# A change to a kernel

A Trainium2 kernel in raw Bass. Each change is traced through the code before it is run; then its result is given, and at the end why.

## The kernel

This version passes the check below. Parts that the changes do not touch are left out, as marked.

~~~python
from contextlib import ExitStack
import concourse.bass as bass
from concourse import mybir
F32 = mybir.dt.float32
F32R = mybir.dt.float32r
BF16 = mybir.dt.bfloat16
I32 = mybir.dt.int32
ALU = mybir.AluOpType
ACT = mybir.ActivationFunctionType
AX = mybir.AxisListType
P = 128
N = 1354
T = -(-N // P)
NP = T * P
CW = 512
C = -(-N // CW)
E = 8
H0 = 256
M0 = H0 // P
H1 = 341
M1 = -(-H1 // P)
K = 3
NONE = 1.0e30
SIGN = -(1 << 31)
PARTS = 3
def rows(t):
    return min(P, N - t * P)
def width(c):
    return min(CW, N - c * CW)
def cols(c):
    return slice(c * CW, c * CW + width(c))
def tiles(c):
    return range(c * CW // P, min(T, (c + 1) * CW // P))
# ... lines 34 to 38 left out
RING1 = 5
PIECES = C * T
def beside(c, i):
# ... lines 42 to 67 left out
    return plan.get(i, [])
LN_ORDER = [(0, c) for c in range(C)] + [(1, 0)]
# ... lines 70 to 75 stand in the diff
    with ExitStack() as ctx:
        def sb(name, shape, dt=F32):
# ... lines 78 to 90 stand in the diff
                        used += n
                assert used <= bytes_, (slot, used, bytes_)
            sb(slot, [P, bytes_ // 4])
            return out
        xT = sb("xT", [P, N])
        zT = sb("zT", [P, NP])
        gruw = sb("gruw", [P, 2, 3 * P])
        hTok = sb("hTok", [P, T, P])
        regL = sb("regL", [P, 6 * CW])
        regR = sb("regR", [P, 1030])
        ident = sb("ident", [P, P])
        sel6 = sb("sel6", [P, 6])
# ... lines 103 to 111 left out
        gru_c = sb("gru_c", [P, 2, 4])
# ... lines 113 to 115 left out
        dcol = sb("dcol", [P, T])
# ... lines 117 to 121 left out
        g16 = sb("g16", [P, 4, 16], F32R)
        rs = sb("rs", [P, 2, 4])
# ... lines 124 to 147 stand in the diff
            [("hW", [P, T, K * P], F32)],
        ])
        (w_ring, masks, eplus) = place("slotE", N * 4, [
            [("w_ring", [P, 2, CW], F32)],
            [("masks", [P, 2, N], BF16)],
            [("eplus", [P, N], F32)],
        ])
        xc_ring = regL[:, 0:2 * CW].rearrange("p (r n) -> p r n", r=2)
# ... lines 156 to 163 stand in the diff
        rank = regR[:, 0:2 * 4 * E * E].rearrange("p (i n) -> p i n", i=2)
        u = regR[:, 512:512 + T * 6].rearrange("p (t j) -> p t j", t=T)
        ur = regR[:, 580:580 + T * 6].rearrange("p (t j) -> p t j", t=T)
        S = [S_a[:, 0, :], S_a[:, 1, :], hTok[:, :, :].rearrange("p t n -> p (t n)")]
        bk = [ctx.enter_context(nc.psum_tensor(f"bank{i}", [P, CW], F32)) for i in range(8)]
        B_SIDE = bk[0]
        B_GNN, B_Y0 = bk[2], bk[3]
        B_GATE = [bk[4], bk[1]]
        B_H = bk[5:8]
        B_MSG = [bk[1], bk[3], bk[4]]
# ... lines 174 to 185 stand in the diff
            x1_ready x2_ready x3_ready x4_ready
# ... lines 187 to 202 stand in the diff
                full = (T - 1) * P
                sp.dma_start(adjT[:, 0:T - 1, cols(c)],
                             adjT_d[0:full, cols(c)].rearrange("(t p) n -> p t n", p=P)).then_inc(s[f"adjT_in{c}"], 16)
                sp.dma_start(adjT[0:N - full, T - 1, cols(c)], adjT_d[full:N, cols(c)]).then_inc(s[f"adjT_in{c}"], 16)
            sp.dma_start(xT[:, :], xT_d).then_inc(s["x_in"], 16)
            sp.dma_start(Wl0[:, :], W_d).then_inc(s["wts0_in"], 16)
            sp.dma_start(rowW[0:1, 0:P], B_d).then_inc(s["wts0_in"], 16)
            sp.dma_start(rowW[0:1, P:P + E], bg_d).then_inc(s["wts0_in"], 16)
            sp.dma_start(rowW[0:1, P + E:P + 2 * E], bias_d).then_inc(s["wts0_in"], 16)
# ... lines 212 to 223 left out
            sp.dma_start(ga[:, :], ga_d).then_inc(s["gat_in"], 16)
            for n, (bi, bh) in enumerate([(ebih_d, ebhh_d), (nbih_d, nbhh_d)]):
                sp.dma_start(gru_b[:, n, 0, :], bi).then_inc(s["gru_in"], 16)
                sp.dma_start(gru_b[:, n, 1, :], bh).then_inc(s["gru_in"], 16)
            sp.dma_start(gruw[:, 0, :], eWih_d).then_inc(s["gru_in"], 16)
            sp.dma_start(gruw[:, 1, :], eWhh_d).then_inc(s["gru_in"], 16)
            sp.wait_ge(s["x2_ready"], C)
            sp.wait_ge(s["hw_ps"], T)
            for t in range(T):
                sp.dma_start(adjR[0:rows(t), t, :], adj_d[t * P:t * P + rows(t), :]).then_inc(s[f"adjR_in{t // 4}"], 16)
# ... lines 234 to 242 stand in the diff
                sp.dma_start(w2s[0:r, :, m, :], w2_d[m * P:m * P + r, :, :]).then_inc(s["w2_in"], 16)
            sp.wait_ge(s["gat_mm"], K * C)
            sp.dma_start(rw[:, :], rw_d).then_inc(s["rw_in"], 16)
            for c in range(C):
                sp.wait_ge(s["x4_ready"], c + 1)
                sp.dma_start(out_d[:, cols(c)], xT[:, cols(c)]).then_inc(s["out_done"], 16)
            sp.wait_ge(s["out_done"], 16 * C)
        @block.gpsimd
        def _(pool):
# ... lines 252 to 274 left out
            for t in range(T):
                r = rows(t)
                blk = adjR[0:r, t, t * P:t * P + r]
                pool.wait_ge(s["dcol_set"], t + 1)
# ... lines 279 to 285 stand in the diff
        CONSTS = 2 + 2 + PARTS
        @block.scalar
        def _(act):
            def ln_square(l, c):
                n, w = LN_AT[l, c], width(c)
                at(act, "ln_xc", n + 1)
                at(act, "ln_z", n - 1)
                nc.scalar.activation(y_ring[:, n % 2, 0:w], xc_ring[:, n % 2, 0:w], ACT.Square).then_inc(s["ln_sq"], 1)
            def ln_rsqrt(l, c):
                n, w = LN_AT[l, c], width(c)
                at(act, "ln_var", n + 1)
                nc.scalar.activation(v_ring[:, n % 2, 0:w], ln_bank(l, c)[:, 0:w], ACT.Ln, bias=eps[:, 0:1]).then_inc(s["ln_log"], 1)
                at(act, "ln_log", n + 1)
                nc.scalar.activation(y_ring[:, n % 2, 0:w], v_ring[:, n % 2, 0:w], ACT.Exp, scale=-0.5).then_inc(s["ln_y0"], 1)
# ... lines 300 to 332 left out
            def router_exp(n):
                at(act, "route_d", n + 1)
                k = len(tiles(n % C)) * E
                nc.scalar.activation(rt[:, 1, 0:k], rt[:, 0, 0:k], ACT.Exp).then_inc(s["route_e"], 1)
            def side(task):
                kind = task[0]
                if kind == "sens":
                    first_reciprocal(task[1] + 2)
                    sensitivity(task[1] + 1)
                elif kind == "center":
                    ln_square(*task[1:])
                elif kind == "var":
                    ln_rsqrt(*task[1:])
                elif kind == "route":
                    router_exp(task[1])
                elif kind == "htok":
                    h_tokens(task[1])
                elif kind == "hw":
                    head_products(task[1])
# ... lines 352 to 371 left out
            for q in range(TILES0):
# ... lines 373 to 376 left out
                nc.scalar.activation(hr_ring[:, q % RING0, 0:w], B_H[q % 3][:, 0:w], ACT.Relu,
                                     bias=b1c[:, e * M0 + m:e * M0 + m + 1]).then_inc(s["h_relu"], 1)
                for task in beside(c, q % (E * M0)):
                    side(task)
            side(("center", 2, C - 1))
            side(("var", 2, C - 1))
            side(("htok", C - 1))
# ... lines 384 to 429 stand in the diff
                if g < K * T:
                    r = rows(g % T)
                    at(act, "s_set", g + 1)
                    row = S[g % 3][0:r, 0:N]
                    nc.scalar.activation(row, row, ACT.Exp, bias=lowest[0:r, g:g + 1], scale=-1.0,
                                         accum_out=den[0:r, g:g + 1]).then_inc(s["p_set"], 1)
                if g >= 2:
# ... lines 437 to 443 stand in the diff
                        if t % 4 == 0 and v == 0:
                            at(act, "gat_mm", k * C + c - 1)
                        nb = min(4, T - 4 * v)
# ... lines 447 to 474 stand in the diff
            def take_side(name, count):
                at(pe, *side_free[0])
                side_free[0] = (name, count)
# ... lines 478 to 505 left out
            def route(n):
                l, c = divmod(n, C)
                at(pe, "ln_z", LN_AT[2 * l + 1, c] + 1)
                take_side("logits_read", n + 1)
                for i, t in enumerate(tiles(c)):
                    o = B_SIDE[:, i * E:(i + 1) * E]
                    mm = nc.tensor.matmul(o, zT[:, t * P:(t + 1) * P], (Wg, rw)[l][:, :], start=True, stop=(l == 1))
                    if l == 0:
                        mm = nc.tensor.matmul(o, one[0:1, 0:1].to_broadcast([1, P]), rowW[0:1, P:P + E], start=False, stop=True)
                mm.then_inc(s["logits_ps"], 1)
                at(pe, "gates_set", n + 1)
                take_side("gt_set", n + 1)
                for i, t in enumerate(tiles(c)):
                    mm = nc.tensor.transpose(B_SIDE[0:16, i * P:(i + 1) * P], g16[:, i, :].bitcast(F32), ident[:, :])
                mm.then_inc(s["gt_ps"], 1)
            def h_tokens(c):
                at(pe, "ln_z", LN_AT[2, c] + 1)
                take_side("htok_set", c + 1)
                for i, t in enumerate(tiles(c)):
                    mm = nc.tensor.transpose(B_SIDE[:, i * P:(i + 1) * P], zT[:, t * P:(t + 1) * P], ident[:, :])
# ... lines 526 to 530 left out
            def side(task):
                kind = task[0]
                if kind == "piece":
                    piece(task[1])
                elif kind == "mean":
                    ln_mean(*task[1:])
                elif kind == "var":
                    ln_var(*task[1:])
                elif kind == "route":
                    route(task[1])
                elif kind == "htok":
                    h_tokens(task[1])
                elif kind == "hw":
                    head_products(task[1])
# ... lines 545 to 607 left out
            def neighbours(j):
# ... lines 609 to 620 left out
                for c in range(C):
                    mm = nc.tensor.matmul(B_E18[c][0:18, 0:width(c)], u18[0:r, j, 0, :], masks[0:r, j % 2, cols(c)],
# ... lines 623 to 637 left out
            nc.tensor.matmul(B_SIDE[0:1, 0:1], negtot[:, 0:1], one[:, 0:1], start=True, stop=True).then_inc(s["neg_ps"], 1)
            at(pe, "flag_set", 1)
            any_negative = pe.value_load(flag[0:1, 0:1], min_val=0, max_val=1)
            at(pe, "e18_set", C)
            with pe.If(any_negative == 1):
                for j in range(T):
                    r = rows(j)
                    at(pe, "nmask_set", j + 1)
                    for c in range(C):
                        mm = nc.tensor.matmul(B_E18[c][0:18, 0:width(c)], u18[0:r, j, 1, :], masks[0:r, j % 2, cols(c)],
# ... lines 648 to 692 stand in the diff
                    at(pe, "q_set", h + 1)
                    for v in range(3):
                        at(pe, "tr_set", 3 * (h - 1) + v + 1)
                        for i in range(min(4, T - 4 * v)):
# ... lines 697 to 727 stand in the diff
                r, w = min(P, H1 - m * P), width(c)
                first = e == 0 and m == 0
# ... lines 730 to 732 left out
                nc.tensor.matmul(B_Y1[:, 0:w], w2s[0:r, e, m, :], m1_ring[0:r, q % RING1, 0:w], start=first,
                                 stop=(e == E - 1 and m == M1 - 1)).then_inc(s["y1_mm"], 1)
            for q in range(TILES1):
                c, e, m = q // (E * M1), q // M1 % E, q % M1
                r, w = min(P, H1 - m * P), width(c)
                if m == 0:
                    at(pe, "s_gated", (q // M1 - 1) * M1)
                    nc.tensor.matmul(B_GATE[q // M1 % 2][:, 0:w], sel16[:, e:e + 1].to_broadcast([16, P]), GT1[:, c, 0:w],
                                     start=True, stop=True).then_inc(s["gate1_ps"], 1)
                    if c == 0:
                        at(pe, "w13_lo", e + 1)
# ... lines 744 to 748 left out
                exact(B_H1[q % 2][0:r, 0:w], (w13hi[:, e, 0, f], w13lo[:, e, 0, f]), x, True, True).then_inc(s["h1_ps"], 1)
                at(pe, "m_set", q - 1)
# ... lines 751 to 756 stand in the diff
        def _(dve):
            def ln_center(l, c):
# ... lines 759 to 761 left out
                nc.vector.tensor_tensor(xc_ring[:, n % 2, 0:w], xT[:, cols(c)], ln_bank(l, c)[:, 0:w], ALU.subtract).then_inc(s["ln_xc"], 1)
# ... lines 763 to 810 left out
            def link(ins):
                step[0] += 1
                ins.then_inc(s["route_step"], 1)
                dve.wait_ge(s["route_step"], step[0])
# ... lines 815 to 859 left out
                nc.vector.tensor_copy(gt, B_SIDE[0:16, 0:k * P]).then_inc(s["gt_set"], 1)
            usw = [u18[:, :, sg, :].rearrange("p t (r j) -> p t r j", r=PARTS) for sg in range(2)]
            def split_u(c):
                a, b = c * 4, c * 4 + len(tiles(c))
                at(dve, "hw_set", 2 * b)
                for part in range(PARTS):
                    src = (u if part == 0 else ur)[:, a:b, :]
                    link(nc.vector.tensor_copy(usw[0][:, a:b, part, :], src))
                    if part + 1 < PARTS:
                        link(nc.vector.tensor_tensor(ur[:, a:b, :], src, usw[0][:, a:b, part, :], ALU.subtract))
                for half in range(2):
                    nc.vector.tensor_copy(usw[1][:, a:b, :, half * K:(half + 1) * K],
                                          usw[0][:, a:b, :, (1 - half) * K:(2 - half) * K]).then_inc(s["u18_set"], 1)
            def positive(j):
                r = rows(j)
                at(dve, "mask_used", j - 1)
                at(dve, "offdiag_set", j + 1)
                if j == 0:
                    at(dve, "gnn_mm", PIECES)
                nc.vector.tensor_scalar(masks[0:r, j % 2, :], adjT[0:r, j, :], 0.0, None, ALU.is_gt).then_inc(s["mask_set"], 1)
# ... lines 880 to 900 left out
            nc.vector.tensor_copy(sel16[:, :], sel16f[:, :]).then_inc(s["sel16_set"], 1)
# ... lines 902 to 933 left out
            for q in range(TILES0):
# ... lines 935 to 939 left out
                nc.vector.tensor_tensor(hr, hr, B_GATE[q // M0 % 2][:, 0:w], ALU.mult).then_inc(s["h_gated"], 1)
                if c and q % (E * M0) == 0:
                    x2(c - 1)
                for task in beside(c, q % (E * M0)):
# ... lines 944 to 983 stand in the diff
            any_negative = dve.value_load(flag[0:1, 0:1], min_val=0, max_val=1)
            with dve.If(any_negative == 1):
                for j in range(T):
                    r = rows(j)
                    at(dve, "nmask_used", j - 1)
                    nc.vector.tensor_scalar(masks[0:r, j % 2, :], adjT[0:r, j, :], 0.0, None, ALU.is_lt).then_inc(s["nmask_set"], 1)
                for c in range(C):
# ... lines 991 to 1031 stand in the diff
                with dve.If(any_negative == 1):
                    n = 8 * g
                    for i in range(2):
# ... lines 1035 to 1045 left out
                dve.sem_inc(s["s_set"], 1)
            def attend(g):
                t = g % T
                r = rows(t)
                at(dve, "p_set", g + 1)
                nc.vector.reciprocal(rden[0:r, g:g + 1], den[0:r, g:g + 1]).then_inc(s["rden_set"], 1)
                at(dve, "rden_set", g + 1)
# ... lines 1053 to 1080 stand in the diff
                sg = s1_ring[0:r, q % 4, 0:w]
                at(dve, "gate1_ps", q // M1 + 1)
                at(dve, "s_silu", q + 1)
                nc.vector.tensor_tensor(sg, sg, B_GATE[q // M1 % 2][0:r, 0:w], ALU.mult).then_inc(s["s_gated"], 1)
                at(dve, "s_gated", q + 1)
# ... lines 1086 to 1091 stand in the diff
            at(dve, "y1_mm", TILES1)
            nc.vector.tensor_tensor(xT[:, cols(C - 1)], xT[:, cols(C - 1)], B_Y1[:, 0:width(C - 1)], ALU.add).then_inc(s["x4_ready"], 1)
def kernel(**inputs):
# ... lines 1095 to 1132 left out
    for name, a in laid.items():
        a = _np.ascontiguousarray(a)
        arrays[f"in_{name}"] = a
        args.append(nc.dram_tensor(f"in_{name}", a.shape, _mybir.dt.from_np(a.dtype), kind="ExternalInput").ap())
    args.append(nc.dram_tensor("outT", (128, 1354), _mybir.dt.float32, kind="ExternalOutput").ap())
# ... lines 1138 to 1140 left out
~~~

## The check

Each version is built for the chip and then run in the instruction-level simulator with its race detector on. The run must end, and the outputs must be finite and agree with the reference within bounds. A version can fail by a data race, a semaphore race, a deadlock, NaN or inf, wrong values, a read of memory that it has not written, or a refusal by the build. The simulator fills memory that was never written with NaN and refuses most reads of bytes that still belong to an earlier tile.

## Change 1, to the kernel above

~~~diff
--- before.py
+++ after.py
@@ -70,6 +70,32 @@
 LN_ORDER += [x[1:] for c in range(C) for i in range(E * M0) for x in beside(c, i) if x[0] == "mean"]
 LN_ORDER += [(2, C - 1)] + [(3, c) for c in range(C)]
 LN_AT = {key: n for n, key in enumerate(LN_ORDER)}
+def attention_sums():
+    steps, waiting = [[] for _ in range(K * T + 3)], []
+    for g in range(K * T + 3):
+        if g >= 3:
+            k, t = divmod(g - 3, T)
+            if t % 4 == 3 or t == T - 1:
+                waiting += [(k, t // 4, j) for j in range(T)]
+        n = 3 if g < (K - 1) * T + 9 else 4 if g < K * T + 2 else len(waiting)
+        steps[g], waiting = waiting[:n], waiting[n:]
+    assert not waiting
+    return steps
+SUMS = attention_sums()
+def at_step(g):
+    k, t = divmod(g, T)
+    out = []
+    if k == 0 and t < 2 * C:
+        out.append(("update" if t % 2 else "gates", 0, t // 2))
+    if g == K * T:
+        out.append(("gates", 1, 0))
+    if g == K * T + 1:
+        out.append(("update", 1, 0))
+    return out
+AFTER = [("gates", 1, 1), ("update", 1, 1), ("mean", 3, 0), ("center", 3, 0), ("gates", 1, 2), ("update", 1, 2),
+         ("table",), ("mean", 3, 1), ("center", 3, 1), ("var", 3, 0), ("scale", 3, 0), ("route", C)]
+BESIDE1 = {1: [("var", 3, 1)], 2: [("scale", 3, 1)], 4: [("mean", 3, 2), ("center", 3, 2)], 6: [("var", 3, 2)],
+           7: [("scale", 3, 2)], 10: [("route", C + 1)], 14: [("route", C + 2)]}
 def build(nc, xT_d, adjT_d, adj_d, W_d, B_d, Wg_d, bg_d, bias_d, W1_d, b1_d, W2_d, b2_d,
           gW_d, gWT_d, ga_d, eWih_d, eWhh_d, ebih_d, ebhh_d, nWih_d, nWhh_d, nbih_d, nbhh_d,
           rw_d, w1_d, w3_d, w2_d, out_d):
@@ -78,13 +104,16 @@
             return ctx.enter_context(nc.sbuf_tensor(name, shape, dt))
         def sem(name):
             return ctx.enter_context(nc.semaphore(name))
+        W13_AT = T * N * 6 // 4 - E * 2 * H1
         def place(slot, bytes_, variants):
             out = []
             for variant in variants:
                 used = 0
                 with ExitStack() as inner:
                     for name, shape, dt in variant:
-                        out.append(inner.enter_context(nc.sbuf_tensor(name, shape, dt)))
+                        tensor = inner.enter_context(nc.sbuf_tensor(name, shape, dt))
+                        if not name.startswith("pad"):
+                            out.append(tensor)
                         n = 2 if dt == BF16 else 4
                         for d in shape[1:]:
                             n *= d
@@ -124,24 +153,26 @@
         negsum = sb("negsum", [P, T])
         negtot = sb("negtot", [P, 1])
         flag = sb("flag", [1, 1], I32)
-        (adjT, qT, S_a, gt_edge, gt_node, z3hi, z3lo, s1_ring, m1_ring, GT1, rw) = place("slotA", T * N * 4, [
+        RINGQ = T * CW
+        (adjT, qT, S_a, gn_d, nsT, ge, z3hi, z3lo, GT1, rw, s1_ring, m1_ring) = place("slotA", T * N * 4, [
             [("adjT", [P, T, N], F32)],
-            [("qT", [P, 2, T, CW], F32), ("S_a", [P, 2, NP], F32)],
-            [("gt_edge", [P, 6, CW], F32)],
-            [("gt_node", [P, 6, CW], F32), ("z3hi", [P, N], F32R), ("z3lo", [P, N], F32R),
-             ("s1_ring", [P, 4, CW], F32), ("m1_ring", [P, RING1, CW], F32), ("GT1", [16, C, CW], F32R),
+            [("qT", [P, 2, T, CW], F32), ("S_a", [P, 2, NP], F32), ("gn_d", [P, CW], F32)],
+            [("pad1", [P, RINGQ], F32), ("nsT", [P, N], F32), ("ge", [P, 4, CW], F32)],
+            [("pad2", [P, RINGQ], F32), ("z3hi", [P, N], F32R), ("z3lo", [P, N], F32R), ("GT1", [16, C, CW], F32R),
              ("rw", [P, E], F32)],
+            [("s1_ring", [P, 4, CW], F32), ("m1_ring", [P, RING1, CW], F32)],
         ])
         (W1hi, W1lo, W2s, zhi, zlo, a_ring, t_ring, hr_ring, msg, GT0, Wl0, Wg, wcat, gWT, b2x, b2hi, b2lo,
-         adjR, mb, w13hi, w13lo, w2s, padX, w13) = place("slotB", T * N * 6, [
+         adjR, mb, gn, w13hi, w13lo, w2s, w13) = place("slotB", T * N * 6, [
             [("W1hi", [P, E, H0], F32R), ("W1lo", [P, E, H0], F32R), ("W2s", [P, E, M0, P], F32),
              ("zhi", [P, 2, CW], F32R), ("zlo", [P, 2, CW], F32R), ("a_ring", [P, 3, CW], F32),
              ("t_ring", [P, 3, CW], F32), ("hr_ring", [P, RING0, CW], F32), ("msg", [P, T, P], F32),
              ("GT0", [16, CW], F32R), ("Wl0", [P, P], F32), ("Wg", [P, E], F32), ("wcat", [P, 3 * P + 6], F32),
              ("gWT", [P, K, P], F32), ("b2x", [16, P], F32), ("b2hi", [16, P], F32R), ("b2lo", [16, P], F32R)],
             [("adjR", [P, T, N], F32), ("mb", [P, T, N], BF16)],
-            [("w13hi", [P, E, 2, H1], F32R), ("w13lo", [P, E, 2, H1], F32R), ("w2s", [P, E, M1, P], F32),
-             ("padX", [P, T * N - 4 * E * H1 - E * M1 * P], F32), ("w13", [P, E, 2, H1], F32)],
+            [("pad3", [P, T * N], F32), ("gn", [P, 3, CW], F32)],
+            [("w13hi", [P, E, 2, H1], F32R), ("w13lo", [P, E, 2, H1], F32R), ("w2s", [P, E, M1, P], F32)],
+            [("pad4", [P, W13_AT], F32), ("w13", [P, E, 2, H1], F32)],
         ])
         (W1f, hW) = place("slotH", T * K * P * 4, [
             [("W1f", [P, E, H0], F32)],
@@ -156,8 +187,9 @@
         y_ring = regL[:, 2 * CW:4 * CW].rearrange("p (r n) -> p r n", r=2)
         v_ring = regL[:, 4 * CW:6 * CW].rearrange("p (r n) -> p r n", r=2)
         e18 = regL[0:18, 0:N]
-        nsT = regL[:, N:2 * N]
-        eminus = nsT
+        e6 = regL[0:6, 0:N]
+        eminus = regL[:, N:2 * N]
+        GRU_BUF = [[ge[:, i, :] for i in range(4)], [gn[:, i, :] for i in range(3)] + [gn_d[:, :]]]
         HALF = N // 2
         neg_row = regR[:, 0:HALF]
         neg_mask = regR[:, HALF:HALF + (HALF + 1) // 2].bitcast(BF16)
@@ -174,12 +206,13 @@
         B_NS = bk[2:5]
         B_E18 = bk[5:8]
         B_ACC = bk[1:4]
-        B_R, B_Z, B_NI, B_NH = bk[5], bk[6], bk[7], bk[4]
+        B_R, B_Z, B_NI, B_NH, B_DIAG = bk[4], bk[1], bk[0], bk[4], bk[1]
+        B_EB = [bk[0], bk[4]]
         B_H1, B_H3, B_Y1 = [bk[5], bk[6]], [bk[7], bk[3]], bk[2]
         def ln_bank(l, c):
             return B_H[c] if l == 0 else B_SIDE
         names = """x_in adjT_in0 adjT_in1 adjT_in2 adjR_in0 adjR_in1 adjR_in2 wts0_in W1_in ffn0_in gat_in gru_in node_in
-            w13_in w2_in rw_in out_done const_raw const_set zpad_set sel16_set
+            w13_in0 w13_in1 w13_in2 w13_in3 w13_in4 w13_in5 w13_in6 w13_in7 w2_in rw_in out_done const_raw const_set zpad_set sel16_set
             ln_mean ln_xc ln_sq ln_var ln_log ln_y0 ln_step ln_z z_hi z_split
             bgs_set W1_split b2_split msg_ps msg_set
             r2_log y0_set y0_sign newton_t newton_y sens_arg sens_exp w_ready gnn_mm
@@ -187,16 +220,22 @@
             logits_ps logits_read route_d route_e route_step gates_set gt_ps gt_set
             gate_ps h_ps h_relu h_gated y_mm v_ps v_set htok_ps htok_set hw_ps hw_set u_step u18_set
             offdiag_set mask_set mask_used ns_mm ns_set e18_set neg_acc neg_max neg_ps flag_set
-            nmask_set nmask_used ne18_mm ne18_set
-            eb_ps eb_fifth eb_set nb_ps nb_fifth nb_set mb_set dcol_set row_diag_set spad_set
+            nmask_set nmask_used ne18_set
+            e6_ps e6_fifth e6_set eb_ps eb_set nb_ps nb_set mb_set dcol_set row_diag_set spad_set
             s_set neg_step p_set rden_set q_set tr_ps tr_set gat_mm es_set
-            gru_ps gru_t gru_a gru_n gru_step deb_ps x_edge gru_bias
+            gru_ps gru_t gru_a gru_n diag_ps x_edge gru_bias
             w13_hi w13_lo gate1_ps h1_ps h3_ps s_silu s_gated m_set y1_mm""".split()
         s = {n: sem(n) for n in names}
         def at(eng, name, value):
             if value > 0:
                 eng.wait_ge(s[name], value)
         block = ctx.enter_context(nc.Block())
+        def mask_tiles(e):
+            return -(-(W13_AT - T * N + (e + 1) * 2 * H1) * 2 // N)
+        def hi_tiles(e):
+            return -(-(e + 1) * 2 * H1 // N)
+        def lo_tiles(e):
+            return -(-(E + e + 1) * 2 * H1 // N)
         @block.sync
         def _(sp):
             def adjT_load(c):
@@ -234,9 +273,10 @@
             sp.wait_ge(s["x_edge"], C)
             sp.dma_start(gruw[:, 0, :], nWih_d).then_inc(s["node_in"], 16)
             sp.dma_start(gruw[:, 1, :], nWhh_d).then_inc(s["node_in"], 16)
-            sp.wait_ge(s["s_set"], K * T)
-            sp.dma_start(w13[:, :, 0, :], w1_d).then_inc(s["w13_in"], 16)
-            sp.dma_start(w13[:, :, 1, :], w3_d).then_inc(s["w13_in"], 16)
+            for e in range(E):
+                sp.wait_ge(s["s_set"], (K - 1) * T + mask_tiles(e))
+                sp.dma_start(w13[:, e, 0, :], w1_d[:, e, :]).then_inc(s[f"w13_in{e}"], 16)
+                sp.dma_start(w13[:, e, 1, :], w3_d[:, e, :]).then_inc(s[f"w13_in{e}"], 16)
             sp.wait_ge(s["q_set"], K * T)
             for m in range(M1):
                 r = min(P, H1 - m * P)
@@ -279,7 +319,7 @@
                 pool.wait_ge(s["neg_acc"], t + 1)
                 pool.affine_select(out=blk, in_=blk, compare_op=ALU.not_equal, fill=0.0, base=0, pattern=[[-1, r]],
                                    channel_multiplier=1).then_inc(s["row_diag_set"], 1)
-            pool.wait_ge(s["x_edge"], 1)
+            pool.wait_ge(s["ns_set"], 1)
             for i in range(2):
                 pool.memset(S[i][:, N:NP], 0.0).then_inc(s["spad_set"], 1)
             pool.memset(S[2][:, N:NP], 0.0).then_inc(s["spad_set"], 1)
@@ -384,46 +424,62 @@
             for t in tiles(C - 1):
                 side(("hw", t))
             act.preload_act_table_set("exp_and_others")
-            for c in range(C):
-                at(act, "ns_mm", c + 1)
-                nc.scalar.copy(nsT[:, cols(c)], B_NS[c][:, 0:width(c)]).then_inc(s["ns_set"], 1)
             for t in range(T):
                 r = rows(t)
                 at(act, f"adjR_in{t // 4}", 16 * len(tiles(t // 4)))
                 at(act, "neg_acc", t)
                 nc.scalar.activation(mb[0:r, t, :], adjR[0:r, t, :], ACT.Relu, scale=-1.0,
                                      accum_out=negsum[0:r, t:t + 1]).then_inc(s["neg_acc"], 1)
-            def gru(n, c, tmp, src):
+            at(act, "flag_set", 1)
+            any_negative = act.value_load(flag[0:1, 0:1], min_val=0, max_val=1)
+            with act.If(any_negative == 1):
+                at(act, "ne18_set", C)
+            for c in range(C):
+                at(act, "e6_ps", c + 1)
+                nc.scalar.mul(e6[:, cols(c)], B_E18[c][0:6, 0:width(c)], -0.2).then_inc(s["e6_fifth"], 1)
+            for c in range(C):
+                at(act, "ns_mm", c + 1)
+                at(act, "mask_set", T)
+                nc.scalar.copy(nsT[:, cols(c)], B_NS[c][:, 0:width(c)]).then_inc(s["ns_set"], 1)
+            def gates(n, c):
                 g, w = n * C + c, width(c)
+                tr, tz, _, es = GRU_BUF[n]
                 if n == 1:
                     at(act, "gat_mm", (K - 1) * C + c + 1)
-                    at(act, "gru_ps", g if c else 0)
-                    nc.scalar.mul(src, B_ACC[c][:, 0:w], 1.0 / K).then_inc(s["es_set"], 1)
+                    at(act, "x3_ready", c)
+                    at(act, "x_edge", C)
+                    nc.scalar.mul(es[:, 0:w], B_ACC[c][:, 0:w], 1.0 / K).then_inc(s["es_set"], 1)
                 at(act, "gru_ps", g + 1)
-                at(act, "x3_ready" if n else "x_edge", c)
-                nc.scalar.activation(tmp[:, 0, 0:w], B_R[:, 0:w], ACT.Tanh, scale=0.5,
-                                     bias=gru_c[:, n, 0:1]).then_inc(s["gru_t"], 1)
-                nc.scalar.activation(tmp[:, 1, 0:w], B_Z[:, 0:w], ACT.Tanh, scale=0.5,
-                                     bias=gru_c[:, n, 1:2]).then_inc(s["gru_t"], 1)
+                at(act, "x_edge", min(g, C))
+                nc.scalar.activation(tr[:, 0:w], B_R[:, 0:w], ACT.Tanh, scale=0.5, bias=gru_c[:, n, 0:1]).then_inc(s["gru_t"], 1)
+                nc.scalar.activation(tz[:, 0:w], B_Z[:, 0:w], ACT.Tanh, scale=0.5, bias=gru_c[:, n, 1:2]).then_inc(s["gru_t"], 1)
+            def update(n, c):
+                g, w = n * C + c, width(c)
+                a = GRU_BUF[n][2][:, 0:w]
                 at(act, "gru_a", g + 1)
-                nc.scalar.activation(tmp[:, 3, 0:w], tmp[:, 2, 0:w], ACT.Tanh,
-                                     bias=gru_c[:, n, 2:3]).then_inc(s["gru_n"], 1)
-            at(act, "flag_set", 1)
-            any_negative = act.value_load(flag[0:1, 0:1], min_val=0, max_val=1)
+                nc.scalar.activation(a, a, ACT.Tanh, bias=gru_c[:, n, 2:3]).then_inc(s["gru_n"], 1)
+            def gat_side(task):
+                if task[0] == "gates":
+                    gates(*task[1:])
+                elif task[0] == "update":
+                    update(*task[1:])
+                elif task[0] == "table":
+                    act.preload_act_table_set("natural_log_exp_and_others")
+                else:
+                    side(task)
             def score_rows(k):
                 for c in range(C):
                     at(act, "eb_ps", C * k + c + 1)
                     if c == 0:
                         at(act, "s_set", T * k)
                         at(act, "mask_used", T)
-                    nc.scalar.mul(eplus[:, cols(c)], B_SIDE[:, 0:width(c)], -0.2).then_inc(s["eb_fifth"], 1)
+                    nc.scalar.copy(eplus[:, cols(c)], B_EB[(C * k + c) % 2][:, 0:width(c)]).then_inc(s["eb_set"], 1)
                 with act.If(any_negative == 1):
                     for c in range(C):
                         at(act, "nb_ps", C * k + c + 1)
-                        nc.scalar.mul(eminus[:, cols(c)], B_SIDE[:, 0:width(c)], -0.2).then_inc(s["nb_fifth"], 1)
+                        nc.scalar.copy(eminus[:, cols(c)], B_EB[0][:, 0:width(c)]).then_inc(s["nb_set"], 1)
             at(act, "gru_bias", 1)
-            for c in range(C):
-                gru(0, c, gt_edge, None)
+            done = 0
             for g in range(K * T + 2):
                 if g < K * T and g % T == 0:
                     score_rows(g // T)
@@ -437,7 +493,7 @@
                     h = g - 2
                     k, t = divmod(h, T)
                     r, c = rows(t), t // 4
-                    if h == 0:
+                    if h == 4:
                         at(act, "x_edge", C)
                     for v in range(3):
                         at(act, "tr_ps", 3 * h + v + 1)
@@ -447,28 +503,29 @@
                         nc.scalar.copy(qT[:, (k * C + c) % 2, 4 * v:4 * v + nb, (t % 4) * P:(t % 4) * P + r],
                                        B_H[v][:, 0:nb * P].rearrange("p (b i) -> p b i", b=nb)[:, :, 0:r]
                                        ).then_inc(s["tr_set"], 1)
-            at(act, "gat_mm", K * C)
-            for c in range(C):
-                gru(1, c, gt_node, gt_node[:, 5, 0:width(c)])
-                if c:
-                    ln_square(3, c - 1)
-                for e in range(c * E // C, (c + 1) * E // C):
-                    at(act, "w13_in", 32)
-                    at(act, "q_set", K * T)
-                    nc.scalar.copy(w13hi[:, e, :, :], w13[:, e, :, :]).then_inc(s["w13_hi"], 1)
-            act.preload_act_table_set("natural_log_exp_and_others")
-            ln_rsqrt(3, 0)
-            ln_square(3, C - 1)
-            for c in range(1, C):
-                ln_rsqrt(3, c)
-            for c in range(C):
-                router_exp(C + c)
+                for task in at_step(g):
+                    gat_side(task)
+                while done < E and g >= (K - 1) * T + mask_tiles(done) + 2:
+                    at(act, f"w13_in{done}", 32)
+                    at(act, "q_set", (K - 1) * T + hi_tiles(done))
+                    nc.scalar.copy(w13hi[:, done, :, :], w13[:, done, :, :]).then_inc(s["w13_hi"], 1)
+                    done += 1
+            assert done >= E - 2
+            for task in AFTER:
+                gat_side(task)
+                if done < E:
+                    at(act, f"w13_in{done}", 32)
+                    at(act, "q_set", (K - 1) * T + hi_tiles(done))
+                    nc.scalar.copy(w13hi[:, done, :, :], w13[:, done, :, :]).then_inc(s["w13_hi"], 1)
+                    done += 1
             for q in range(TILES1):
                 c, m = q // (E * M1), q % M1
                 r, w = min(P, H1 - m * P), width(c)
                 at(act, "h1_ps", q + 1)
                 at(act, "m_set", q - 3)
                 nc.scalar.activation(s1_ring[0:r, q % 4, 0:w], B_H1[q % 2][0:r, 0:w], ACT.Silu).then_inc(s["s_silu"], 1)
+                for task in BESIDE1.get(q, []):
+                    side(task)
         @block.tensor
         def _(pe):
             side_free = [("ln_z", 0)]
@@ -648,45 +705,82 @@
                                               start=(j == 0), stop=(j == T - 1))
                     mm.then_inc(s["nmask_used"], 1)
                 at(pe, "ne18_set", C)
-            def score_rows(k):
-                for c in range(C):
-                    take_side("eb_set", C * k + c + 1)
-                    nc.tensor.matmul(B_SIDE[:, 0:width(c)], sel6[0:18, k:k + 1].to_broadcast([18, P]),
-                                     e18[:, cols(c)], start=True, stop=True).then_inc(s["eb_ps"], 1)
+            for c in range(C):
+                nc.tensor.matmul(B_E18[c][0:6, 0:width(c)], sel6[0:18, :], e18[:, cols(c)], start=True, stop=True
+                                 ).then_inc(s["e6_ps"], 1)
+            def score_row(n):
+                k, c = divmod(n, C)
+                at(pe, "eb_set", n - 1)
+                if n == 1:
+                    at(pe, "ns_set", C)
+                if k == 1 and c == 0:
+                    at(pe, "x_edge", C)
+                if k >= 1 and c == 1:
+                    with pe.If(any_negative == 1):
+                        at(pe, "nb_set", C * k)
+                at(pe, "e6_set", c + 1)
+                nc.tensor.matmul(B_EB[n % 2][:, 0:width(c)], ident[0:6, k:k + 1].to_broadcast([6, P]),
+                                 e6[:, cols(c)], start=True, stop=True).then_inc(s["eb_ps"], 1)
+            def negative_rows(k):
                 with pe.If(any_negative == 1):
                     for c in range(C):
                         at(pe, "eb_set", C * (k + 1))
                         at(pe, "nb_set", C * k + c)
-                        nc.tensor.matmul(B_SIDE[:, 0:width(c)], sel6[0:18, K + k:K + k + 1].to_broadcast([18, P]),
-                                         e18[:, cols(c)], start=True, stop=True).then_inc(s["nb_ps"], 1)
+                        nc.tensor.matmul(B_EB[0][:, 0:width(c)], ident[0:6, K + k:K + k + 1].to_broadcast([6, P]),
+                                         e6[:, cols(c)], start=True, stop=True).then_inc(s["nb_ps"], 1)
                     at(pe, "nb_set", C * (k + 1))
-            def gru(n, c, src):
+            def gates(n, c):
                 g, w = n * C + c, width(c)
-                at(pe, "gru_n", g)
-                at(pe, "gru_a", g)
+                src = GRU_BUF[1][3][:, 0:w] if n else nsT[:, cols(c)]
+                at(pe, "x3_ready" if n else "x_edge", c)
+                at(pe, "eb_set", C * K if n else C)
+                if n:
+                    at(pe, "node_in", 32)
+                    at(pe, "es_set", c + 1)
+                else:
+                    at(pe, "gru_in", 96)
+                    at(pe, "ns_set", C)
                 hz = zT[:, cols(c)]
                 for b, i in ((B_R, 0), (B_Z, 1)):
                     nc.tensor.matmul(b[:, 0:w], gruw[:, 0, i * P:(i + 1) * P], src, start=True, stop=False)
                     nc.tensor.matmul(b[:, 0:w], gruw[:, 1, i * P:(i + 1) * P], hz, start=False, stop=True)
-                nc.tensor.matmul(B_NI[:, 0:w], gruw[:, 0, 2 * P:3 * P], src, start=True, stop=True)
-                nc.tensor.matmul(B_NH[:, 0:w], gruw[:, 1, 2 * P:3 * P], hz, start=True, stop=True).then_inc(s["gru_ps"], 1)
-                take_side("x3_ready" if n else "x_edge", c + 1)
+                nc.tensor.matmul(B_NI[:, 0:w], gruw[:, 0, 2 * P:3 * P], src, start=True, stop=True).then_inc(s["gru_ps"], 1)
+            def update(n, c):
+                g, w = n * C + c, width(c)
+                at(pe, "gru_t", 2 * (g + 1))
+                nc.tensor.matmul(B_NH[:, 0:w], gruw[:, 1, 2 * P:3 * P], zT[:, cols(c)], start=True, stop=True)
                 for i, t in enumerate(tiles(c)):
                     r = rows(t)
-                    mm = nc.tensor.matmul(B_SIDE[:, i * P:i * P + r], dcol[0:r, t:t + 1].to_broadcast([r, P]),
+                    mm = nc.tensor.matmul(B_DIAG[:, i * P:i * P + r], dcol[0:r, t:t + 1].to_broadcast([r, P]),
                                           ident[0:r, 0:r], start=True, stop=True)
-                mm.then_inc(s["deb_ps"], 1)
-            pe.wait_ge(s["gru_in"], 96)
+                mm.then_inc(s["diag_ps"], 1)
+                side_free[0] = ("x3_ready" if n else "x_edge", c + 1)
+            def gat_side(task):
+                if task[0] == "gates":
+                    gates(*task[1:])
+                elif task[0] == "update":
+                    update(*task[1:])
+                else:
+                    side(task)
             at(pe, "dcol_set", T)
-            at(pe, "ns_set", C)
-            for c in range(C):
-                gru(0, c, nsT[:, cols(c)])
-            at(pe, "x_edge", C)
-            at(pe, "gru_n", C)
+            for n in range(C):
+                score_row(n)
+            negative_rows(0)
             pe.wait_ge(s["spad_set"], 3)
             for g in range(K * T + 3):
-                if g < K * T and g % T == 0:
-                    score_rows(g // T)
+                k, t = divmod(g, T)
+                if 1 <= k < K and t == 0:
+                    score_row(C * k + 2)
+                    negative_rows(k)
+                for kk, c, j in SUMS[g]:
+                    r, w = rows(j), width(c)
+                    if j == 0:
+                        at(pe, "tr_set", 3 * (kk * T + tiles(c)[-1] + 1))
+                        at(pe, "x_edge", C)
+                    mm = nc.tensor.matmul(B_ACC[c][:, 0:w], hW[0:r, j, kk * P:(kk + 1) * P], qT[0:r, (kk * C + c) % 2, j, 0:w],
+                                          start=(kk == 0 and j == 0), stop=(kk == K - 1 and j == T - 1))
+                    if j == T - 1:
+                        mm.then_inc(s["gat_mm"], 1)
                 if 1 <= g <= K * T:
                     h = g - 1
                     r = rows(h % T)
@@ -697,31 +791,15 @@
                             j = 4 * v + i
                             mm = nc.tensor.transpose(B_H[v][:, i * P:i * P + r], S[h % 3][0:r, j * P:(j + 1) * P], ident[0:r, 0:r])
                         mm.then_inc(s["tr_ps"], 1)
-                if g >= 3:
-                    h = g - 3
-                    k, t = divmod(h, T)
-                    if t % 4 == 3 or t == T - 1:
-                        c = t // 4
-                        w = width(c)
-                        at(pe, "tr_set", 3 * (h + 1))
-                        for j in range(T):
-                            r = rows(j)
-                            mm = nc.tensor.matmul(B_ACC[c][:, 0:w], hW[0:r, j, k * P:(k + 1) * P], qT[0:r, (k * C + c) % 2, j, 0:w],
-                                                  start=(k == 0 and j == 0), stop=(k == K - 1 and j == T - 1))
-                        mm.then_inc(s["gat_mm"], 1)
-            pe.wait_ge(s["node_in"], 32)
-            for c in range(C):
-                at(pe, "es_set", c + 1)
-                gru(1, c, gt_node[:, 5, 0:width(c)])
-                if c:
-                    side(("mean", 3, c - 1))
-            side(("var", 3, 0))
-            side(("mean", 3, C - 1))
-            for c in range(1, C):
-                side(("var", 3, c))
-            pe.wait_ge(s["rw_in"], 16)
-            for c in range(C):
-                route(C + c)
+                if k < K - 1 and t == T - 2:
+                    score_row(C * (k + 1))
+                    score_row(C * (k + 1) + 1)
+                for task in at_step(g):
+                    gat_side(task)
+            for task in AFTER:
+                if task == ("mean", 3, 0):
+                    pe.wait_ge(s["rw_in"], 16)
+                gat_side(task)
             pe.wait_ge(s["w2_in"], 16 * M1)
             def down1(q):
                 c, e, m = q // (E * M1), q // M1 % E, q % M1
@@ -751,6 +829,8 @@
                 exact(B_H3[q % 2][0:r, 0:w], (w13hi[:, e, 1, f], w13lo[:, e, 1, f]), x, True, True).then_inc(s["h3_ps"], 1)
                 if q >= LAG1:
                     down1(q - LAG1)
+                for task in BESIDE1.get(q, []):
+                    side(task)
             for q in range(TILES1 - LAG1, TILES1):
                 down1(q)
         @block.vector
@@ -944,40 +1024,42 @@
                     side(task)
             x2(C - 1)
             side(("center", 2, C - 1))
-            side(("scale", 2, C - 1))
-            for j in range(2, 4 + len(tiles(C - 1))):
-                positive(j)
-            split_u(C - 1)
-            for j in range(4 + len(tiles(C - 1)), T):
-                positive(j)
-            for t in range(T):
+            def row_diagonal(t):
                 r = rows(t)
                 at(dve, f"adjR_in{t // 4}", 16 * len(tiles(t // 4)))
-                if t == 0:
-                    at(dve, "ns_mm", C)
-                if t:
-                    at(dve, "dcol_set", t)
+                at(dve, "dcol_set", t)
                 nc.vector.tensor_tensor_reduce(rank[0:r, 0, 0:r], adjR[0:r, t, t * P:t * P + r], ident[0:r, 0:r], 1.0, 0.0,
                                                ALU.mult, ALU.add, dcol[0:r, t:t + 1]).then_inc(s["dcol_set"], 1)
-            for c in range(C):
-                at(dve, "mask_used", T)
-                nc.vector.tensor_copy(e18[:, cols(c)], B_E18[c][0:18, 0:width(c)]).then_inc(s["e18_set"], 1)
+            def edge_mask(t):
+                r = rows(t)
+                at(dve, "row_diag_set", t + 1)
+                at(dve, "neg_acc", t + 1)
+                nc.vector.tensor_scalar(mb[0:r, t, :], adjR[0:r, t, :], 0.0, NONE, ALU.is_le, ALU.mult).then_inc(s["mb_set"], 1)
+            side(("scale", 2, C - 1))
+            for j in range(2, T):
+                positive(j)
+                if j == 3 + len(tiles(C - 1)):
+                    split_u(C - 1)
+                for t in (2 * j - 10, 2 * j - 9):
+                    if 0 <= t < T:
+                        row_diagonal(t)
+                for t in (2 * j - 14, 2 * j - 13):
+                    if 0 <= t < T:
+                        edge_mask(t)
             dve.wait_ge(s["gru_in"], 96)
             for n in range(2):
                 link(nc.vector.tensor_tensor(gru_c[:, n, 0:2], gru_b[:, n, 0, 0:2], gru_b[:, n, 1, 0:2], ALU.add))
                 link(nc.vector.tensor_scalar(gru_c[:, n, 0:2], gru_c[:, n, 0:2], 0.5, None, ALU.mult))
                 link(nc.vector.tensor_copy(gru_c[:, n, 2:3], gru_b[:, n, 0, 2:3]))
                 nc.vector.tensor_copy(gru_c[:, n, 3:4], gru_b[:, n, 1, 2:3]).then_inc(s["gru_bias"], 1)
-            for t in range(T):
-                r = rows(t)
-                at(dve, "row_diag_set", t + 1)
-                at(dve, "neg_acc", t + 1)
-                nc.vector.tensor_scalar(mb[0:r, t, :], adjR[0:r, t, :], 0.0, NONE, ALU.is_le, ALU.mult).then_inc(s["mb_set"], 1)
             at(dve, "neg_acc", T)
             link(nc.vector.memset(negtot[:, :], 0.0))
             link(nc.vector.tensor_reduce(negtot[:, :], negsum[:, 0:T - 1], AX.X, ALU.max))
             nc.vector.tensor_tensor(negtot[0:rows(T - 1), :], negtot[0:rows(T - 1), :], negsum[0:rows(T - 1), T - 1:T],
                                     ALU.max).then_inc(s["neg_max"], 1)
+            for c in range(C):
+                at(dve, "mask_used", T)
+                nc.vector.tensor_copy(e18[:, cols(c)], B_E18[c][0:18, 0:width(c)]).then_inc(s["e18_set"], 1)
             at(dve, "neg_ps", 1)
             nc.vector.tensor_scalar(flag[0:1, 0:1], B_SIDE[0:1, 0:1], 0.0, None, ALU.is_gt).then_inc(s["flag_set"], 1)
             at(dve, "flag_set", 1)
@@ -991,41 +1073,38 @@
                     at(dve, "nmask_used", T)
                     at(dve, "e18_set", C)
                     nc.vector.tensor_tensor(e18[:, cols(c)], e18[:, cols(c)], B_E18[c][0:18, 0:width(c)], ALU.add).then_inc(s["ne18_set"], 1)
-            def gru(n, c, tmp):
+            for c in range(C):
+                at(dve, "e6_fifth", c + 1)
+                nc.vector.scalar_tensor_tensor(out=e6[:, cols(c)], in0=B_E18[c][0:6, 0:width(c)], scalar=-1.0, in1=e6[:, cols(c)],
+                                               op0=ALU.mult, op1=ALU.min).then_inc(s["e6_set"], 1)
+            for t in range(2 * (T - 1) - 12, T):
+                edge_mask(t)
+            def update(n, c):
                 g, w = n * C + c, width(c)
-                tr, tz, a, nn, d, _ = (tmp[:, i, 0:w] for i in range(6))
+                tr, tz, a, d = (x[:, 0:w] for x in GRU_BUF[n])
                 at(dve, "gru_t", 2 * (g + 1))
                 link(nc.vector.tensor_scalar(tr, tr, 0.5, 0.5, ALU.mult, ALU.add))
                 link(nc.vector.tensor_scalar(tz, tz, 0.5, 0.5, ALU.mult, ALU.add))
+                at(dve, "diag_ps", g + 1)
                 link(nc.vector.scalar_tensor_tensor(out=a, in0=B_NH[:, 0:w], scalar=gru_c[:, n, 3:4], in1=tr, op0=ALU.add, op1=ALU.mult))
                 nc.vector.tensor_tensor(a, a, B_NI[:, 0:w], ALU.add).then_inc(s["gru_a"], 1)
                 at(dve, "gru_n", g + 1)
-                link(nc.vector.tensor_tensor(d, zT[:, cols(c)], nn, ALU.subtract))
+                link(nc.vector.tensor_tensor(d, zT[:, cols(c)], a, ALU.subtract))
                 link(nc.vector.tensor_tensor(d, d, tz, ALU.mult))
-                link(nc.vector.tensor_tensor(d, d, nn, ALU.add))
-                at(dve, "deb_ps", g + 1)
-                link(nc.vector.tensor_tensor(d, d, B_SIDE[:, 0:w], ALU.mult))
-                nc.vector.tensor_tensor(xT[:, cols(c)], xT[:, cols(c)], d, ALU.add).then_inc(s["x_edge" if n == 0 else "x3_ready"], 1)
-            for c in range(C):
-                gru(0, c, gt_edge)
-            def leaky(dst, c, done, k):
-                nc.vector.scalar_tensor_tensor(out=dst[:, cols(c)], in0=B_SIDE[:, 0:width(c)], scalar=-1.0, in1=dst[:, cols(c)],
-                                               op0=ALU.mult, op1=ALU.min).then_inc(s[done], 1)
-            def score_rows(k):
-                for c in range(C):
-                    at(dve, "eb_fifth", C * k + c + 1)
-                    leaky(eplus, c, "eb_set", k)
-                at(dve, "eb_set", C * (k + 1))
-                with dve.If(any_negative == 1):
-                    for c in range(C):
-                        at(dve, "nb_fifth", C * k + c + 1)
-                        leaky(eminus, c, "nb_set", k)
-                    at(dve, "nb_set", C * (k + 1))
+                link(nc.vector.tensor_tensor(d, d, a, ALU.add))
+                link(nc.vector.tensor_tensor(d, d, B_DIAG[:, 0:w], ALU.mult))
+                nc.vector.tensor_tensor(xT[:, cols(c)], xT[:, cols(c)], d, ALU.add).then_inc(s["x3_ready" if n else "x_edge"], 1)
+            def gat_side(task):
+                if task[0] == "update":
+                    update(*task[1:])
+                elif task[0] != "gates":
+                    side(task)
             def scores(g):
                 t = g % T
                 r = rows(t)
                 row, low = S[g % 3][0:r, 0:N], lowest[0:r, g:g + 1]
                 at(dve, "tr_ps", 3 * (g - 2))
+                at(dve, "mb_set", t + 1)
                 nc.vector.tensor_tensor_reduce(row, eplus[0:r, :], mb[0:r, t, :], 1.0, 3.0e38,
                                                ALU.add, ALU.min, low).then_inc(s["neg_step"], 1)
                 at(dve, "neg_step", g + 1)
@@ -1053,28 +1132,31 @@
                 row = S[g % 3][0:r, 0:N]
                 nc.vector.scalar_tensor_tensor(out=row, in0=row, scalar=rden[0:r, g:g + 1], in1=adjR[0:r, t, :],
                                                op0=ALU.mult, op1=ALU.mult).then_inc(s["q_set"], 1)
-            dve.wait_ge(s["mb_set"], T)
-            for g in range(K * T + 1):
+            done = 0
+            def split_lo():
+                at(dve, "w13_hi", done + 1)
+                at(dve, "q_set", (K - 1) * T + lo_tiles(done))
+                nc.vector.tensor_tensor(w13lo[:, done, :, :], w13[:, done, :, :], w13hi[:, done, :, :].bitcast(F32),
+                                        ALU.subtract).then_inc(s["w13_lo"], 1)
+            for g in range(K * T + 2):
                 if g < K * T:
                     if g % T == 0:
-                        score_rows(g // T)
+                        at(dve, "eb_set", C * (g // T + 1))
+                        with dve.If(any_negative == 1):
+                            at(dve, "nb_set", C * (g // T + 1))
                     scores(g)
-                if g:
+                if 1 <= g <= K * T:
                     attend(g - 1)
-            for c in range(C):
-                gru(1, c, gt_node)
-                if c:
-                    side(("center", 3, c - 1))
-                for e in range(c * E // C, (c + 1) * E // C):
-                    at(dve, "w13_hi", e + 1)
-                    nc.vector.tensor_tensor(w13lo[:, e, :, :], w13[:, e, :, :], w13hi[:, e, :, :].bitcast(F32),
-                                            ALU.subtract).then_inc(s["w13_lo"], 1)
-            side(("scale", 3, 0))
-            side(("center", 3, C - 1))
-            for c in range(1, C):
-                side(("scale", 3, c))
-            for c in range(C):
-                route(C + c)
+                for task in at_step(g):
+                    gat_side(task)
+                while done < E and g >= (K - 1) * T + max(mask_tiles(done) + 3, lo_tiles(done) + 1):
+                    split_lo()
+                    done += 1
+            for task in AFTER:
+                gat_side(task)
+                if done < E:
+                    split_lo()
+                    done += 1
             for q in range(TILES1):
                 c, e, m = q // (E * M1), q // M1 % E, q % M1
                 r, w = min(P, H1 - m * P), width(c)
@@ -1086,6 +1168,8 @@
                 at(dve, "h3_ps", q + 1)
                 at(dve, "y1_mm", q - RING1 + 1)
                 nc.vector.tensor_tensor(m1_ring[0:r, q % RING1, 0:w], sg, B_H3[q % 2][0:r, 0:w], ALU.mult).then_inc(s["m_set"], 1)
+                for task in BESIDE1.get(q, []):
+                    side(task)
                 if c and q % (E * M1) == LAG1 - 1:
                     at(dve, "y1_mm", c * E * M1)
                     nc.vector.tensor_tensor(xT[:, cols(c - 1)], xT[:, cols(c - 1)], B_Y1[:, 0:width(c - 1)], ALU.add).then_inc(s["x4_ready"], 1)
~~~

### Trace

1. Hunks in order.
 - Module level: `attention_sums`, `SUMS`, `at_step`, `AFTER`, `BESIDE1` schedule the work.
 - `place`: variants named `pad*` are dropped from the results; `W13_AT` is new.
 - slotA/slotB: new layouts with `gn_d, nsT, ge, gn`, and `w13` at an offset.
 - regL: `e6`, and `eminus` as its own view.
 - Banks: B_R=bk4, B_Z=bk1, B_NI=bk0, B_NH=bk4, B_DIAG=bk1, B_EB=[bk0,bk4].
 - Semaphores: `w13_in0..7`, e6_*, `diag_ps`; `ne18_mm`, `eb_fifth`, `gru_step`, `deb_ps` removed.
 - sync: w13 loaded per expert behind `s_set`. pool: pad memsets wait on `ns_set`.
 - act, pe, dve: GRU split into gates/update; attention sums spread out; layer-norm and routing moved beside later loops.

2. Sizes. N=1354, T=11, C=3, K=3, NP=1408. slotA is 59576 bytes, or 14894 words. Variant 2: 2*11*512=11264, plus 2816, plus 512 = 14592. Variant 3: 5632+1354+2048=9034. Variant 4: 5632+2708+1536+8=9884. Variant 5: 2048+2560=4608. slotB is 22341 words. Variant 1 only changes its neighbours. gn variant: 14894+1536=16430. Weights: w13hi and w13lo 5456 each, w2s 8*3*128=3072, total 13984. W13_AT=22341-5456=16885, so w13 ends at about 22341. All fit, and `gn` (about 14894..16430) ends below w13 at about 16885.

3. slotA overlap. qT is words 0..11264: index 0 is 0..5632, index 1 is 5632..11264. S_a is 11264..14080, gn_d 14080..14592. nsT is 5632..6986 and ge about 6986..9034, both inside qT index 1. z3hi is 5632..6986, z3lo about 6986..8340, GT1 about 8340..9876, rw about 9876..9884, also index 1. s1_ring/m1_ring are 0..4608, index 0.

4. Who uses qT index 1 first? (k*C+c)%2=1 first at k=0, c=1, h=4. Act waits `x_edge` C at h==4. Act emits h=4 at g=6, before at_step(6). at_step for k==0 and t<6 yields gates0@0, update0@1, gates1@2, update1@3, gates2@4, update2@5. All edge updates precede g=6, so x_edge can reach 3 without act's later work. DVE emits update(0,2) at g=5, after scores(5) and attend(4). No cycle there.

5. Last use of qT parity. n=k*C+c: the last chunk is 8 (index 0), and chunk 7 (index 1) is k=2, c=1. z3hi/z3lo/GT1/rw overwrite index 1. rw's DMA waits gat_mm 9. z3 writes follow scale(3,0) in AFTER, where gates(1,1) waited gat_mm 8, after chunk 7's sums. s1_ring over index 0 needs gat_mm 9, which act waits in gates(1,2).

6. SUMS. Entries are added at g-3 with t=3, 7, 10, i.e. g=6, 10, 13, 17, 21, 24, 28, 32, 35. n=3 for g<31, 4 for g<35, all at g=35. Chunk 0: 11 entries at g=6..9 (3,3,3,2); chunk 1 arrives at g=10: 3,3,3 (g10-12), then 2 plus one of chunk 2 at g=13; chunk 2 uses 1@13, 3@14,15,16, leaving 1 @17; k=1 chunk 0 arrives at 17: 2@17, 3@18,19,20 done; chunk 1 @21: 3,3,3, then at g=24 2+1; chunk 2: 1@24, 3@25,26,27, 1@28; k=2 chunk 0: 2@28, 3@29,30, leaving 3, at g=31 n=4 takes 3; chunk 1 arrives at 32: 4@32, 4@33, 3@34; chunk 2 arrives at 35: all 11 at g=35. The assert closes.

7. Act waits before reusing qT: the printed fragment gives `at(act,"gat_mm", k*C+c-1)` at t%4==0. For h=8 (chunk 2), gat_mm 1, emitted by pe at g=9; act handles h=8 at g=10. For h=11 (chunk 3) gat_mm 2 is reached at pe g=13, while act waits at g=13 and pe's g=13 runs SUMS before the transposes of h=12. Chunk 2's own sums need tr_set for h=10, act g=12. For h=15 (chunk 4), gat_mm 3, pe g=17, act g=17. PE g=17 sums need tr_set 3*15 (h=14, act g=16). For h=19, gat_mm 4, pe g=20, act g=21. h=22: gat_mm 5 at pe g=24, act g=24; needs tr_set of h≤21 only. h=26: gat_mm 6 at pe g=28, act g=28. h=30: gat_mm 7 at pe g=31, act g=32. No cycle.

8. PE at g waits `q_set` h+1 = g and `tr_set` 3(h-1)+v+1, produced by act at g' with h'=g-2, i.e. the same g. Act at g first issues Exp(g), which waits s_set g+1; DVE at scores(g) waits tr_ps 3(g-2), i.e. transposes of row g-3, PE iteration g-2. Fine.

9. Side tasks at g. PE gates(0,0) at g=0 waits eb_set 3, ns_set. Act copies eplus in score_rows(0) at g=0 before gates. PE update(0,0) at g=1 waits gru_t 2, issued by act at its g=0. Act at g=1 does Exp(1), then update(0,0) waits gru_a 1; DVE update at g=1, after scores(1) and attend(0). DVE update waits gru_n 1, which act issues at g=1 after Exp(1). DVE g=2 follows. No cycle. At g=2 act's gates waits x_edge 1, DVE g=1. PE gates(0,1) waits x_edge 1. PE's transposes at g=2 need q_set 2, DVE attend(1) at g=2, needing p_set 2, act g=1.

10. Do banks collide? B_ACC is bk1..3; B_Z and B_DIAG are bk1, ACC[0] is first written at g=6 after x_edge C. B_NS=bk2..4 is released by ns_set before gates writes bk4 and by x_edge for the rest. score_row n=1 writes bk4 after ns_set C. score_row n=0 writes bk0, which held B_SIDE's negtot product, read for the flag; PE waits flag_set 1. Score row n=2 (bk0) waits eb_set 1. Transposes at g=1 write bk5-7, B_E18/e6: PE waited e6_set for each c through score_row. B_H then is free.

11. Node gates. gates(1,0) at g=33: PE waits eb_set 9, node_in 32, es_set 1. Act gates(1,0) waits gat_mm 2*3+1=7, x_edge C, writes es into gn_d (14080..14592, beside S_a). B_Z=bk1 is ACC[0]. Is ACC[0] read before it is overwritten? es_set 1 follows the mul. Also gates(1,1) and gates(1,2) read ACC[1]=bk2 and ACC[2]=bk3, untouched. B_H uses bk5-7, not the gates. Does PE reach gates(1,0) at g=33? Its g=33 transposes h=32 first. Act at g=33 has h=31 copies. Act's `ge`/`gn` buffers: gn is slotB words 14894..16430, roughly, inside mb (BF16, 7447 words from about 14894). gn covers mb rows up to 3072 BF16 elements: tiles 0,1,2 (1354 each, 2708..4062). Written at g=33 by act after p_set/s_set: act's Exp(32) waited s_set 33, so all mb reads are done.

12. w13 against mb. mask_tiles(e)=ceil((1991+(e+1)*682)*2/1354): e=0 gives ceil(5346/1354)=4; e=7 gives 14894/1354=11. The DMA waits s_set 22+4; DVE's reads of mb tiles 0..3 at k=2 precede. The increment of s_set comes through `dve.sem_inc`, whose ordering against the DVE's reads sits partly in omitted lines; `at(dve,"neg_step",g+1)` waits for the first read. With `any_negative`, the same mb row may be read by omitted code.

13. w13hi over adjR. hi_tiles(e)=ceil((e+1)*682/1354)·: uses 2*H1=682 words. (e+1)*2*H1 = 682(e+1) = words? w13hi per expert is 2*341=682 words, over adjR rows of 1354 words. hi_tiles(0)=1, hi_tiles(7)=ceil(5456/1354)=5. q_set 22+5. lo_tiles(7)=ceil(10912/1354)=9. Act loop condition: g>=22+mask_tiles+2; e=0 at g=28. Values mask: e0 4, e1 ceil(6710/1354)=5, e2 ceil(8074/1354)=6, e3 9438→7, e4 10802→8, e5 12166→9, e6 13530→10, e7 14894→11. Act e at g=28..35; loop ends at g=34, so done=7≥6; e7 in AFTER. s_set 26 for e0 is DVE g=25. No cycle.

14. w2s occupies words 10912..13984; its DMA waits q_set 33, so adjR reads are over. xT reads by AFTER's LN are after x3_ready; PE side mean reads xT, ordered through omitted LN lines.

15. DVE w13lo: split_lo at g≥22+max(mask+3, lo+1). e0 waits w13_hi 1 (act g=28) at g=29; lo_tiles(0)=ceil(9*682/1354)=5, q_set 27 by g=27. e7 max(14,10)=14: g=36, beyond. e6 g=35? range ends at K*T+1=34: e5 at g=34. DVE done=6. AFTER takes e6, e7.

16. LN/AFTER order. Is `LN_ORDER` (3,0),(3,1),(3,2) consistent? Yes: mean(3,0), center; mean(3,1), center; var(3,0). Act: `at(act,"ln_z", n-1)` for y_ring in ln_square(3,1) with n: needs ln_z n-1, i.e. scale of n-2, the chunk (2,2), done. ln_square(3,2) at q=4 needs ln_z of (3,0), scaled in AFTER. PE: mean(3,1) on B_SIDE waits side_free; var(3,0) before scale(3,0). But bank 0 alternates mean(3,1) then var(3,0); center precedes var in every engine. In the edge phase regL holds e18/e6/eminus; xc_ring spans regL 0..1024, first written by center(3,0) after the last score_row's read.

17. bk0 in the node phase: B_NI=bk0 and B_SIDE=bk0. update sets side_free to x3_ready c+1, and mean(3,0) takes it after update(1,1): x3_ready 2. Then gates(1,2) writes bk0 (B_NI) after mean(3,0) wrote bk0. gates waits x3_ready 2, eb_set, node_in, es_set 3. Does it wait for center(3,0)'s read of bk0 (`ln_xc`)? AFTER order: gates(1,1), update(1,1), mean(3,0), center(3,0), gates(1,2). On PE center has no action, so PE issues gates(1,2) directly after mean. The DVE reads bank 0 in `tensor_tensor(xc..., xT, ln_bank, subtract)`. Is it covered by es_set 3? Act issues ln_square(3,0), waiting `ln_xc` n+1, at ("center",3,0), before gates(1,2), whose mul increments es_set 3. Act is strict FIFO and its sequencer reached es_set only after ln_xc. So PE's es_set 3 implies the read is done.

18. Then mean(3,1) after update(1,2): side_free x3_ready 3, covering the NI read. After gates(1,2), var(3,0) takes side after center. Side_free from mean(3,0) is overwritten by update, harmless by step 17.

19. BESIDE1: bk0 is only side. B_GATE=[bk4,bk1], B_H3=bk7,bk3, B_Y1=bk2. First gate write to bk4 follows x3_ready 3. route(C) before TILES1 waits. Chunk 1's tiles start at q=24; scale(3,1) at 2, route(C+1) at 10; chunk 2 starts q=48; route at 14. Inside q, does act deadlock? PE q=1: h1 matmuls for q=1, then var(3,1), waiting ln_sq from AFTER. Act q=1: Silu(1) then var. DVE q=2 scale. PE at q=4: mean(3,2), needs side free of var(3,1), ln_z, DVE q=2. PE q=10 route waits gates_set from DVE q=10, which needs h3_ps 11, issued by PE at q=10 before the side; also y1_mm 10-5+1=6, needing down1 up to 5. LAG1 is not printed; PE at q=10 has issued down1 up to q-LAG1, so LAG1≤5 suffices (RING1=5). Act router_exp at q=10 after Silu(10). Fine.

20. Pad memsets: S_a[:, :, N:NP] lies over adjT words 11264+; ns_set≥1 follows act's `mask_set` T wait and ns_mm 1. adjT's negative-branch reads (`nmask_set`) precede through ne18_set C in act's branch. ns_mm 1 only shows one chunk, but adjT's other readers are masks and gnn pieces; are ns matmuls from adjT? The printed lines use masks. nsT itself is written over adjT after mask_set T, and the same wait closes the reads of the positive masks. Scores write S_a after eb_set 3, later still. hTok padding (S[2]) needs readers of hTok done: those are ns matmuls, whose lines are omitted. hTok row 2's pad is words 1354..1408, in tile 10, columns 74..128. ns_mm 1 could be chunk 0 only. In `neighbours(j)` the loop is j outside and c inside, so ns chunk 0's final matmul at j=10 uses hTok tile 10, and chunks 1 and 2 also read hTok[0:r,10,:] after ns_mm 1. Question: can the memset of hTok[:,10,74:128] overlap those reads?

21. ns_set 1 comes from act after ns_mm 1. If ns_mm increments per c inside j==10, PE may still be on chunks 1 and 2, reading hTok tile 10 as lhsT while the pool writes it. The former wait, `x_edge` 1, followed gru(0,0), which sat behind PE's ns_set C, so the hazard was closed. Does anything else slow act? Act waits e6_ps C before the nsT copies: `for c: at(act,"e6_ps",c+1)`. PE issues the e6 products after all ns matmuls, in order, and matmuls complete in program order. So ns_set 1 implies e6_ps 3, hence every ns read complete. The question closes on `at(act, "e6_ps", c + 1)`.

22. e6 in place: regL[0:6,0:N] overwrites e18 rows 0..5 while PE still reads e18. Act mul of chunk c waits e6_ps c+1, so that chunk's read is done; e18 chunks are distinct columns. B_E18[c] written by PE after e18_set C (or ne18_set). In the negative case PE waits ne18_set C. `ident[0:6, k:k+1]` selects row k. DVE negates with min: min(-x,-0.2x), as before.

23. eminus = regL N..2N, 2708≤3072, clear of e6. DVE's score read of eplus against act's next copy: `s_set` T*k. PE pre-issues score_row(3(k+1)) and +1 at t=9; eb_set n-1 waits: n=3 waits 2, n=4 waits 3. eb_set 3 exists, and n=5 waits 4, act g=11. At g=9 PE writes bk0 for n=3 after x_edge C, and n=4 writes bk4. At k=1→2, n=6 waits 5, n=7 (g=20) waits 6. n=5 at bk4? 5%2=1, and n=4 is bk0. Correction: n=3 uses bk4, n=4 bk0. n=3 then waits `x_edge` C too, covering NH. n=4 on bk0 waits nb_set C*k. For k=2, n=7 at bk4, n=6 at bk0: the negative rows of k=1 also used bk0, but PE waited nb_set C*(k+1) in negative_rows. Closed. n=7's eb_set 6 wait at g=20 is met by act g=11.

24. Row diagonals: for j=5..10 t=0..11 covers all; edge_mask from j=7..10: t=0..7, remainder from 2*10-12=8 to 10. Covered once each. row_diag reads adjR, rank scratch in regR; pool zeroes after dcol_set and neg_acc. DVE's edge_mask waits neg_acc t+1; act's neg_acc needs table/hw tasks finished, which need DVE split? hw_set precedes split_u. act's `neg_acc` runs after hw tiles, whose PE feed does not need masks beyond. PE neighbours(j) may wait for mask_set. mask j needs mask_used j-1 by PE, independent of act except omitted lines. adjR load waits hw_ps, x2_ready; DVE issues x2(C-1) first.

25. Weighing. No fault certain on the printed lines. The riskiest access is the PE's B_NI write to bank 0 over the pending layer-norm read, closed by `es_set` behind act's `ln_xc` wait, with the hTok pad memset second, closed by `e6_ps`. The remaining risk sits in unprinted lines around `s_set` and the side waits. The forecast is a pass.

Verdict before the run: it passes the check (chance of passing: 72 in 100).

### Result

The version read memory that it had not written, or went out of bounds.

~~~text
RuntimeError: Attempt to read data for sbuf tensor GT1 (id: 48) accessed memory that's potentially conflicting with
  - qT (line 114, 
~~~

## Trying a fix

The cut message says a read of `GT1` met bytes still belonging to `qT`. Step 3's layout puts `GT1` at about words 8340 to 9876, inside `qT` index 1, so the read came before the write. `route(n)` ends on the PE with `take_side("gt_set", n + 1)`, which waits only for the previous holder; `gt_set` n + 1 is met at the next `take_side`. Before the change `route(C + 1)` followed and supplied it. Now `AFTER` ends with `("route", C)`, and the next side user is `("var", 3, 1)` in `BESIDE1[1]`. At q = 0 the gate matmul therefore reads `GT1[:, 0, 0:w]` without `gt_set` 4. Step 19's ordering claim misses this. The reader must wait for `gt_set` C + c + 1, at the gate matmul itself, covering the three chunks.

~~~diff
--- before.py
+++ after.py
@@ -816,4 +816,5 @@
                 if m == 0:
                     at(pe, "s_gated", (q // M1 - 1) * M1)
+                    at(pe, "gt_set", C + c + 1)
                     nc.tensor.matmul(B_GATE[q // M1 % 2][:, 0:w], sel16[:, e:e + 1].to_broadcast([16, P]), GT1[:, c, 0:w],
                                      start=True, stop=True).then_inc(s["gate1_ps"], 1)
~~~

The gate matmuls wait for 4, 5 and 6, the counts of routes 3, 4 and 5. Each route's PE work precedes its wait: before the loop, at q = 10 and at q = 14, against reads from q = 0, 24 and 48. The DVE copies need nothing from the waiting matmuls, so no cycle is added. What remains is the unprinted wait for `z3hi` and `z3lo`, likely in the lines before the h1 product, and value errors hidden by the early stop. Chance of passing: 77 in 100.

The patched version passed the check.

The run confirms that one added wait clears the fault; it was not run on a chip. It is a cure: the 4 holds chunk 0's read until the copy lands. The 5 repeats what `route(C + 2)` waits at q = 14, and the 6 lies behind `s_gated` 45. No needed overlap is lost. "need nothing from the waiting matmuls" is too wide: copies 5 and 6 follow chunk 0's gates, which wait only for 4. The remark on `z3hi` and `z3lo` guessed at left-out lines.

## Why change 1 failed

A wait made by the next user of a bank protects the bank; it protects a reader of the copied result only if it stands before that reader. In the passing code `route(C + 1)` followed `route(C)` at once, and its first `take_side` waited `gt_set` 4 ahead of the loop.

At q = 0 the other wait gives nothing: `(q // M1 - 1) * M1` is -3, and `w13_lo` is waited only after the gate matmul. The engines are ordered only by semaphores (Trainium skill, the architecture overview), so a chip could gate expert outputs with stale attention data whenever the copy is late; this was not run.

The trace in hindsight. Step 19 went wrong: "route(C) before TILES1 waits." It took issue order on the tensor engine for completion of the vector engine's copy. Listing what follows `("route", C)` on the tensor engine gives `w2_in`, then the q = 0 gate with a negative `s_gated` threshold, and nothing about `gt_set`.

Step 5 closed only the reuse after `qT`'s last reader, never the first write before `GT1`'s first read. Step 25 then put the remaining risk in unprinted lines, though this gap is in printed ones.

The later chunks were safe: at q = 24 the wait is `s_gated` 21, so the vector engine is past its q = 14 side tasks; at q = 48 it is 45. In the patched version only the 4 therefore supplies an order that was missing.

To carry over. When a wait for one task's result is made lazily by the next task, and a change moves that next task later, check that the first consumer of the result (here the q = 0 gate matmul) still comes after a wait that proves the result is written. That wait may be on the producer's own semaphore or on a later one that implies it, as `s_gated` 21 and 45 do here, but its count must be one that only the finished write allows; a threshold of zero or less proves nothing.
